# A change to a kernel

A Trainium2 kernel in raw Bass. Each change is traced through the code before it is run; then its result is given, and at the end why.

## The inputs

The reference program's inputs, by name, type and shape:

~~~text
x: float32 [4, 512, 512]
ctx_1024: float32 [4, 512, 256]
g_xattn: float32 [1]
g_ffn: float32 [1]
L0_xattn_in_proj_w: float32 [512, 256]
L0_xattn_conv_w: float32 [512, 4]
L0_xattn_conv_b: float32 [512]
L0_xattn_x_proj_w: float32 [48, 512]
L0_xattn_dt_proj_w: float32 [512, 16]
L0_xattn_dt_proj_b: float32 [512]
L0_xattn_A_log: float32 [512, 16]
L0_xattn_D: float32 [512]
L0_ffn_w_ln1: float32 [512]
L0_ffn_wq: float32 [512, 512]
L0_ffn_bq: float32 [512]
L0_ffn_wk: float32 [512, 512]
L0_ffn_bk: float32 [512]
L0_ffn_wv: float32 [512, 512]
L0_ffn_bv: float32 [512]
L0_ffn_wo: float32 [512, 512]
L0_ffn_w_ln2: float32 [512]
L0_ffn_w_router: float32 [512, 8]
L0_ffn_w_gate_e: float32 [8, 512, 352]
L0_ffn_w_up_e: float32 [8, 512, 352]
L0_ffn_w_down_e: float32 [8, 352, 512]
L0_ffn_w_sh_gate: float32 [512, 1408]
L0_ffn_w_sh_up: float32 [512, 1408]
L0_ffn_w_sh_down: float32 [1408, 512]
L0_ffn_w_sh_eg: float32 [512, 1]
~~~

## The kernel

This version passes the check below. Parts that the changes do not touch are left out, as marked.

~~~python
import numpy as np
from contextlib import ExitStack
import concourse.bass as bass
from concourse import mybir
B, L, H = 4, 512, 512
DC = 256
DI, NS, DR = 512, 16, 16
TAPS = 4
NH, HD = 16, 32
NE, EI = 8, 352
NU = 12
P = 128
T4 = L // P
KC = H // P
HB = 2
TH = HB * T4
CW = [128, 128, 96]
# ... lines 18 to 23 left out
def build(nc, x_in, ctx_in, gates_in, w_in_in, chan_in, xproj_in, dtproj_in, watt_in, bqk_in,
# ... lines 25 to 29 left out
    ds = bass.ds
    SCALE = float(HD) ** -0.5
    ctx = ExitStack()
    with ctx:
        def sem(name):
            return ctx.enter_context(nc.semaphore(name))
# ... lines 36 to 40 left out
        xs = keep("xs", [P, B * T4, H])
        ident = keep("ident", [P, P])
# ... lines 43 to 45 left out
        chan = keep("chan", [P, T4, TAPS + 3 + NS])
# ... lines 47 to 64 left out
        wah = mid("wah", [P, KC, 4 * H], f32r)
# ... lines 66 to 68 left out
        wraw = scn("wraw", [P, 4 * H])
# ... lines 70 to 74 left out
        DL = scn("DL", [P, T4, L])
        DU = scn("DU", [P, T4, L])
        ZS = scn("ZS", [P, T4, L])
        YA = scn("YA", [P, T4, L])
        HS = scn("HS", [P, 2, T4, L])
        GB = scn("GB", [P, 2, T4, L])
        T2, T1 = HS[:, 0], HS[:, 1]
        U2 = GB[:, 0]
        xd = scn("xd", [DR + 2 * NS, L])
        Ct = scn("Ct", [P, T4, NS])
# ... lines 85 to 106 left out
        EX = att("EX", [P, 2, 2, L])
        PT = att("PT", [P, 2, 2, L])
        QB, RC, RS = EX[:, 0], EX[:, 1], PT[:, 0]
        wagain = [t[:].rearrange("p a b l -> p (a b l)") for t in (EX, PT)]
# ... lines 111 to 118 left out
        abn = att("abn", [P, T4, 6])
        amv = att("amv", [P, T4, 2])
# ... lines 121 to 156 left out
        A23 = pb("A23", [P, 2, L])
        A45 = pb("A45", [P, 2, L])
        A67 = pb("A67", [P, 2, L])
        bank = [t[:, k, :] for t in (A01, A23, A45, A67) for k in range(2)]
        Q = bank[0:4]
        DA = bank[4:6]
        HT = bank[6:8]
        SB = [A01, A23]
        PB = A45
        CX, WK = bank[6], bank[7]
        FG, FU, FD = bank[0:2], bank[2:4], bank[4:6]
        EB = bank[6:8]
# ... lines 169 to 172 left out
        const_in = sem("const_in")
        x_in_s = [sem(f"x_loaded{h}") for h in range(2)]
        ctx_in_s = [sem(f"ctx_loaded{h}") for h in range(2)]
        consts = sem("consts")
        scanw_in = [sem(f"scan_weights_loaded{h}") for h in range(2)]
        ddiag_s = sem("ddiag_made")
        rows_made = sem("rows_of_constants_made")
        z_bn, z_mv, z_norm, z_n, z_t, z_done = [sem("z_" + n) for n in
                                                ("stats", "meanvar", "norm", "normed", "tanh", "done")]
        xp_mm, cv_init, cv_tap, u_t, u_done = [sem(n) for n in
                                               ("inproj_ready", "conv_started", "conv_tap", "u_tanh", "u_done")]
        xd_mm, xd_ready, b_stored = sem("xdbl_product"), sem("xdbl_ready"), sem("b_stored")
        bb_in = [sem("b_rows_loaded0"), sem("b_rows_loaded1")]
        ct_mm, ct_ready = sem("c_transposed"), sem("c_ready")
        dt_mm, dt_abs, dt_rel, dt_e, dt_l, dl_done, du_done = [sem("delta_" + n) for n in
                                                               ("product", "abs", "relu", "exp", "log", "done", "times_u")]
        yi_mm, yi_done, zT_ready = sem("du_term_product"), sem("y_started"), sem("z_transposed")
        dA_ready, gb_ready, scan_done = sem("decay_ready"), sem("input_ready"), sem("scan_done")
        hT_ready, y_acc, y_z, x1_done = sem("states_transposed"), sem("y_added"), sem("y_gated"), sem("x1_done")
        wraw_in, wah_done, wal_done = sem("att_weights_loaded"), sem("att_weights_hi"), sem("att_weights_lo")
        attc_in = [sem(f"att_consts_loaded{h}") for h in range(2)]
        rt_split = sem("router_split")
        a_bn, a_mv, a_norm, a_xl, a_hp = [sem("att_" + n) for n in ("stats", "meanvar", "norm", "normed", "scaled")]
        h1_mm, h1_hi, h1_lo = sem("h1_transposed"), sem("h1_hi"), sem("h1_lo")
        v_mm, v_done = sem("v_product"), sem("v_ready")
        qk_mm, qb_ready, rot_mm, rope_c, rope_s, qk_done = [sem(n) for n in
                                                            ("qk_product", "qk_biased", "qk_rotated", "rope_cos", "rope_sin", "qk_ready")]
        s_mm, mx_done, ex_done = sem("scores_ready"), sem("row_max"), sem("probs_ready")
        t_mm, pt_a, pt_b, pv_mm = sem("probs_transposed"), sem("probs_copied_even"), sem("probs_copied_odd"), sem("pv_ready")
        ri_done, p_done, cth_done, ctl_done = [sem(n) for n in
                                               ("row_sum_inverse", "probs_normed", "context_hi", "context_lo")]
        wo_mm, xm_done, xacc_done, sq_done, r2_s, hp2_done = [sem(n) for n in
                                                              ("wo_product", "residual_done", "residual_summed", "square_sum", "rms2", "h2_scaled")]
        h2_mm, hw_done, h2h_done, h2l_done, h2h_kept, h2l_kept, rt_mm, lg_done = [
            sem(n) for n in ("h2_transposed", "h2_weighted", "h2_hi", "h2_lo", "h2_hi_kept", "h2_lo_kept",
                             "router_product", "logits_ready")]
        gt, gt_e, gt_t, att_done = sem("gating_step"), sem("gating_exp"), sem("gating_tanh"), sem("attention_done")
        wg_in, wd_in = sem("gate_up_loaded"), sem("down_loaded")
        wgh_s, wgl_s, wdh_s, wdl_s = sem("gate_up_hi"), sem("gate_up_lo"), sem("down_hi"), sem("down_lo")
        gu_mm, f_t, f_p, f_a, f_ah, f_al = [sem(n) for n in
# ... lines 213 to 218 stand in the diff
        C_G4 = 8
        C4 = 4
        C_X1 = 4
        C_BST = 16
        C_ZT = 1
        C_SC = 8
        C_HT = 8
        C_YA = 4
        C_GB = 4
# ... lines 228 to 231 left out
        NL = 4
        GT = 11 + 4 * TH
        block = ctx.enter_context(nc.Block())
        def beside(unit, before, step, after):
            def run(e, prepare=None):
                for g in range(HB, B):
# ... lines 238 to 242 left out
                    with e.Fori(0, UN - last) as i:
# ... lines 244 to 250 left out
        def column(i, j):
            n = i * (SU // T4) + j // T4
            return slice(n, n + 1) if isinstance(n, int) else ds(n, 1)
        def wait_apart(e, what, value):
            e.wait_ge(const_in, 96)
            e.wait_ge(what, value)
# ... lines 257 to 270 left out
        def _(sp):
# ... lines 272 to 310 left out
            def expert_stage(half):
# ... lines 312 to 321 left out
                else:
# ... lines 323 to 327 left out
                    for g in range(HB, B):
# ... lines 329 to 331 left out
                        sp.wait_ge(xd_ready, g + 1)
                        sp.dma_start(b_scratch[g], exd[DR:DR + NS, :]).then_inc(b_stored, 16)
                        sp.wait_ge(b_stored, 16 * g + 16 + C_BST)
                        with sp.Fori(0, UN) as i:
                            unit(i + (UQ * (g - HB) + UP))
                            for n in range(SU // T4):
                                sp.wait_ge(gb4, T4 * NS * (g - HB) + SU * i + T4 * (n - 2) + T4 + C_G4)
                                sp.dma_start(eBB[:, n % 2, :], b_scratch[g, ds(4 * i + n, 1), :]
                                             .partition_broadcast(P)).then_inc(bb_in[n % 2], 16)
                experts_ended(sp, half)
                sp.dma_start(out[half], xs[:, half * TH:(half + 1) * TH, :]).then_inc(stored, 16)
# ... lines 343 to 348 left out
        def _(pe):
            pe.sem_inc(hT_ready, C_HT)
# ... lines 351 to 355 left out
            def split_product(out_, parts, rhs_parts, n):
                for k in range(n):
                    for j, (a, b) in enumerate(((0, 0), (0, 1), (1, 0))):
                        mm = nc.tensor.matmul(out_, parts[a](k), rhs_parts[b](k),
                                              start=(k == 0 and j == 0), stop=(k == n - 1 and j == 2))
                return mm
            def scan_stage(half):
# ... lines 363 to 365 left out
                    pe.wait_ge(const_in, 96)
                pe.wait_ge(ddiag_s, T4 * (half + 1))
                with pe.Fori(HB * half, HB * half + HB) as g:
                    for et in range(T4):
                        pe.wait_ge(x1_done, T4 * g + et + 1 - T4 + C_X1)
                        for k in range(DC // P):
                            mm = nc.tensor.matmul(Q[et], w_in[:, k, et * P:(et + 1) * P],
# ... lines 373 to 380 stand in the diff
                    wait_apart(pe, xd_ready, g + 1)
                    n3 = DR + 2 * NS
                    for tt in range(T4):
                        mm = nc.tensor.transpose(Q[1][:, tt * n3:(tt + 1) * n3],
                                                 xd[:, tt * P:(tt + 1) * P], ident[0:n3, 0:n3])
                    mm.then_inc(ct_mm, 1)
                    for et in range(T4):
                        if et == 3:
                            pe.wait_ge(ct_ready, g + 1)
# ... lines 390 to 395 stand in the diff
                                                  U2[:, et, tt * P:(tt + 1) * P], ddiag[:, et, :],
                                                  start=True, stop=True)
                        mm.then_inc(yi_mm, 1)
                    pe.wait_ge(z_done, g + 1)
                    for tt in range(T4):
                        pe.wait_ge(yi_done, T4 * g + tt + 1)
                        for rt in range(T4):
                            mm = nc.tensor.transpose(Q[tt][:, rt * P:(rt + 1) * P],
                                                     ZS[:, rt, tt * P:(tt + 1) * P], ident[:])
                        mm.then_inc(zT_ready, 1)
                    with pe.Fori(0, NS // NL) as i:
                        for n in range(NL):
                            step = NS * g + NL * i + n
                            pe.wait_ge(scan_done, T4 * step + T4 + C_SC)
                            for tt in range(T4):
                                pe.wait_ge(y_acc, T4 * step + tt - 1 + C_YA)
                                for et in range(T4):
                                    mm = nc.tensor.transpose(HT[tt % 2][:, et * P:(et + 1) * P],
                                                             HS[:, n % 2, et, tt * P:(tt + 1) * P], ident[:])
                                mm.then_inc(hT_ready, 1)
            def attention_stage(half):
                scan_ended(pe, half)
# ... lines 418 to 425 stand in the diff
                    for k in range(KC):
                        mm = nc.tensor.transpose(bank[k][:, tt * P:(tt + 1) * P],
                                                 hp[:, tt, k * P:(k + 1) * P], ident[:])
                    if tt == T4 - 1:
# ... lines 430 to 435 stand in the diff
                    pe.wait_ge(h1_lo, KC * g + KC)
                    for tt in range(T4):
                        split_product(bank[tt],
                                      [lambda k, w=w: w[:, k, tt * P:(tt + 1) * P] for w in (h1h, h1l)],
                                      [lambda k, w=w: w[:, k, 2 * H:3 * H] for w in (wah, wal)], KC
                                      ).then_inc(v_mm, 1)
                    def product(m):
                        pe.wait_ge(qb_ready, 8 * g + m - 1 + C2)
                        split_product(bank[4 + m % 2],
                                      [lambda k, w=w: w[:, k, m * P:(m + 1) * P] for w in (wah, wal)],
# ... lines 446 to 457 left out
                    def scores(u, a):
                        i, hpair = divmod(u, NH // 2)
                        W = P * (i + 1)
# ... lines 461 to 469 left out
                        mm = nc.tensor.matmul(SB[u % 2][:, a, W - P:W], identb[:], maskb[:],
                                              start=False, stop=True)
                        if a:
                            mm.then_inc(s_mm, 1)
                    def turn(u):
# ... lines 475 to 478 left out
                        for a in range(2):
                            for kb in range(i + 1):
                                mm = nc.tensor.transpose(PB[:, a, kb * P:(kb + 1) * P],
                                                         EX[:, u % 2, a, kb * P:(kb + 1) * P], ident[:])
                        mm.then_inc(t_mm, 1)
                    def weigh(u, a):
# ... lines 485 to 491 left out
                        for kb in range(i + 1):
                            mm = nc.tensor.matmul(CX[r:r + HD, m * P:(m + 1) * P],
# ... lines 494 to 498 left out
                    def finish(i, step):
# ... lines 500 to 507 left out
                        if step == 1:
                            pe.wait_ge(hp2_done, t + 1)
                            for k in range(KC):
                                mm = nc.tensor.transpose(WK[:, k * P:(k + 1) * P],
# ... lines 512 to 540 left out
            def expert_stage(half):
# ... lines 542 to 568 left out
                def before(g, j):
# ... lines 570 to 585 left out
                    if j == 13:
                        wait_apart(pe, xd_ready, g + 1)
                        n3 = DR + 2 * NS
                        for tt in range(T4):
                            mm = nc.tensor.transpose(EB[1][:, tt * n3:(tt + 1) * n3],
# ... lines 591 to 601 left out
                    if j in (26, 27, 28, 29):
# ... lines 603 to 608 left out
                        for et in range(T4):
                            mm = nc.tensor.matmul(EB[tt % 2][:, et * P:(et + 1) * P],
# ... lines 611 to 613 left out
                def step(g, i, j):
# ... lines 615 to 617 left out
                    for tt in range(T4):
                        mm = nc.tensor.transpose(EB[1][:, tt * P:(tt + 1) * P],
                                                 eHS[:, j % 2, tt * P:(tt + 1) * P], ident[:])
                    mm.then_inc(hT_ready, 1)
                def after(g):
                    for tt in range(T4):
                        if tt == 0:
                            pe.wait_ge(scan_done, T4 * NS * (g + 1) + C_SC)
# ... lines 626 to 628 left out
                        for rt in range(T4):
                            mm = nc.tensor.transpose(EB[tt % 2][:, rt * P:(rt + 1) * P],
                                                     eZS[:, rt, tt * P:(tt + 1) * P], ident[:])
                        mm.then_inc(zT_ready, 1)
                if half:
                    with pe.Fori(NU, 2 * NU) as k:
# ... lines 635 to 645 left out
        def _(act):
# ... lines 647 to 649 left out
            def make_consts():
                act.wait_ge(const_in, 96)
                nc.scalar.activation(identb[:], ident[:], ACT.Copy).then_inc(consts, 1)
                nc.scalar.activation(maskb[:], mask[:], ACT.Copy).then_inc(consts, 1)
                nc.scalar.activation(tg[:, 0:2], gates[:], ACT.Tanh).then_inc(consts, 1)
                nc.scalar.activation(aneg[:], chan[:, :, TAPS + 3:], ACT.Exp).then_inc(consts, 1)
                act.wait_ge(consts, 4)
                nc.scalar.activation(aneg[:], aneg[:], ACT.Copy, scale=-1.0).then_inc(consts, 1)
                nc.scalar.activation(tg[:, 2:4], tg[:, 0:2], ACT.Copy, scale=0.5).then_inc(consts, 1)
                nc.scalar.activation(tgq[:], tg[:, 1:2], ACT.Copy, scale=0.25).then_inc(consts, 1)
                act.wait_ge(consts, 7)
            def scan_stage(half):
                if half:
# ... lines 663 to 689 stand in the diff
                    act.wait_ge(ct_mm, g + 1)
                    n3 = DR + 2 * NS
                    nc.scalar.activation(Ct[:], Q[1][:, 0:T4 * n3].rearrange("p (t n) -> p t n", n=n3)[:, :, DR + NS:n3],
                                         ACT.Copy).then_inc(ct_ready, 1)
                    for et in range(T4):
# ... lines 695 to 710 stand in the diff
                            for et in range(T4):
                                act.wait_ge(scan_done, T4 * step + et - 1 + C_SC)
                                nc.scalar.activation(DA[et % 2], DL[:, et, :], ACT.Exp,
                                                     scale=aneg[:, et, ds(NL * i + n, 1)]).then_inc(dA_ready, 1)
            def attention_stage(half):
# ... lines 716 to 725 stand in the diff
                        act.wait_ge(xacc_done, T4 * (g - 1) + tt + 1)
                        act.wait_ge(h2_mm, T4 * (g - 1) + tt + 1)
                    nc.scalar.activation(XL[:, tt, :], xs[:, T4 * g + tt, :], ACT.Identity,
                                         bias=ast[:, 2, tt:tt + 1], scale=ast[:, 1, tt:tt + 1]
                                         ).then_inc(a_xl, 1)
                    act.wait_ge(a_xl, T4 * g + tt + 1)
                    nc.scalar.activation(hp[:, tt, :], XL[:, tt, :], ACT.Copy,
# ... lines 733 to 738 stand in the diff
                    act.wait_ge(h1_mm, g + 1)
                    for k in range(KC):
                        nc.scalar.activation(h1h[:, k, :], bank[k], ACT.Copy, scale=wln[:, 0, k:k + 1]
                                             ).then_inc(h1_hi, 1)
                    for m in range(8):
                        act.wait_ge(qk_mm, 8 * g + m + 1)
                        act.wait_ge(rot_mm, 8 * g + m - 1 + C2)
                        act.wait_ge(rope_c, 8 * g + m - 1 + C2)
                        nc.scalar.activation(QB[:, m % 2, :], bank[4 + m % 2], ACT.Identity,
                                             bias=bqk[:, m:m + 1]).then_inc(qb_ready, 1)
                    def probs(u):
                        i, hpair = divmod(u, NH // 2)
                        W = P * (i + 1)
                        act.wait_ge(mx_done, U0 + u + 1)
                        act.wait_ge(t_mm, U0 + u - 1 + C2)
                        for a in range(2):
                            ins = nc.scalar.activation(EX[:, u % 2, a, 0:W], SB[u % 2][:, a, 0:W], ACT.Exp,
                                                       bias=nm[:, u % 2, a:a + 1],
                                                       accum_out=rs[:, u % 2, a:a + 1])
                        ins.then_inc(ex_done, 1)
                    def copy_even(u):
                        W = P * (u // (NH // 2) + 1)
                        act.wait_ge(t_mm, U0 + u + 1 + C2)
                        act.wait_ge(pv_mm, U0 + u - 1 + C2)
                        nc.scalar.activation(PT[:, u % 2, 0, 0:W], PB[:, 0, 0:W], ACT.Copy).then_inc(pt_a, 1)
                    def finish(i, step):
                        t = T4 * g + i
                        if step == 0:
                            act.wait_ge(pv_mm, U0 + 8 * i + 8 + C2)
                            nc.scalar.activation(cth[:], CX.rearrange("p (k t) -> p k t", k=KC), ACT.Copy
# ... lines 769 to 773 left out
                        if step == 2:
                            act.wait_ge(r2_s, 3 * t + 3)
                            nc.scalar.activation(hp[:, i, :], XL[:, i, :], ACT.Copy,
                                                 scale=r2[:, 1, i:i + 1]).then_inc(hp2_done, 1)
                        if step == 3:
                            act.wait_ge(hw_done, t + 1)
                            nc.scalar.activation(cth[:], hw[:], ACT.Copy).then_inc(h2h_done, 1)
                            nc.scalar.activation(h2h[:, :, ds((g - HB * half) * L + i * P, P)], hw[:], ACT.Copy
# ... lines 782 to 797 left out
            def expert_stage(half):
# ... lines 799 to 808 left out
                def unit(k, place=lambda j: None, more=True):
                    S0 = NG * NCH * k
                    def tanh(s):
                        act.wait_ge(gu_mm, S0 + s + 1 + C1)
                        act.wait_ge(f_p, S0 + s - 1 + C2)
                        nc.scalar.activation(ft[0:CW[s % NCH], s % 2, :], FG[s % 2][0:CW[s % NCH], :], ACT.Tanh,
                                             scale=0.5).then_inc(f_t, 1)
# ... lines 816 to 835 left out
                    for c in range(KC):
                        if more:
                            split(k + 1, c)
                        if c < KC - 1:
                            place(2 * NG * NCH + 1 + c)
                def before(g, j):
                    if j in (2, 4, 6, 8):
                        et = j // 2 - 1
                        act.wait_ge(xp_mm, T4 * g + et + 1)
                        nc.scalar.activation(eDL[:, et, :], EB[et % 2], ACT.Identity,
                                             bias=chan[:, et, TAPS:TAPS + 1],
                                             scale=chan[:, et, TAPS - 1:TAPS]).then_inc(cv_init, 1)
                    if j in (4, 6, 8, 10):
                        et = j // 2 - 2
                        act.wait_ge(cv_tap, 12 * g + 3 * et + 3)
                        nc.scalar.activation(eYA[:, et, :], eDL[:, et, :], ACT.Tanh, scale=0.5).then_inc(u_t4, 1)
                    if j in (7, 9):
                        act.wait_ge(z_norm, 4 * g + 4)
                        for rt in (j - 7, j - 6):
                            nc.scalar.activation(eZS[:, rt, :], xs[:, T4 * g + rt, :], ACT.Identity,
                                                 bias=ezst[:, 3, rt:rt + 1], scale=ezst[:, 1, rt:rt + 1]
                                                 ).then_inc(z_n, 1)
                    if j in (12, 14):
                        act.wait_ge(z_n, T4 * g + T4)
                        act.wait_ge(u_d4, T4 * (g - HB) + T4)
                        nc.scalar.activation(eYA[:, j - 12:j - 10, :], eZS[:, j - 12:j - 10, :], ACT.Tanh,
                                             scale=0.5).then_inc(z_t4, 1)
                    if j == 13:
                        act.wait_ge(xd_mm, g + 1)
                        act.wait_ge(b_stored, 16 * g + C_BST)
                        nc.scalar.activation(exd[:], EB[0][0:DR + 2 * NS, :], ACT.Copy, scale=0.5
                                             ).then_inc(xd_ready, 1)
                    if j == 15:
                        act.wait_ge(ct_mm, g + 1)
                        n3 = DR + 2 * NS
                        nc.scalar.activation(eCt[:], EB[1][:, 0:T4 * n3].rearrange("p (t n) -> p t n", n=n3)
                                             [:, :, DR + NS:n3], ACT.Copy).then_inc(ct_ready, 1)
                    if j in (17, 19, 21, 23):
                        et = (j - 17) // 2
                        act.wait_ge(dt_mm, T4 * g + et + 1)
                        act.wait_ge(z_d4, 2 * (g - HB) + 2)
                        nc.scalar.activation(eYA[:, et, :], EB[et % 2], ACT.Abs,
                                             bias=chan[:, et, TAPS + 1:TAPS + 2]).then_inc(dt_abs, 1)
                    if j == 24:
                        act.wait_ge(dt_abs, T4 * g + T4)
                        nc.scalar.activation(eYA[:], eYA[:], ACT.Exp, scale=-1.0).then_inc(dt_e, 1)
                    if j == 25:
# ... lines 883 to 889 stand in the diff
                    act.wait_ge(scan_done, q + C_SC)
                    nc.scalar.activation(EB[0], eDL[:, j % T4, :], ACT.Exp,
                                         scale=aneg[:, j % T4, column(i, j)]).then_inc(dA_ready, 1)
                for c in range(KC):
                    split(NU * half, c)
                if half:
                    with act.Fori(NU, 2 * NU - 1) as k:
# ... lines 897 to 906 left out
        def _(dve):
            dve.sem_inc(x1_done, C_X1)
            dve.sem_inc(scan_done, C_SC)
            dve.sem_inc(y_acc, C_YA)
# ... lines 911 to 916 left out
            def stats(rows, six, two, s_six, s_two, g):
                for t in range(T4):
                    nc.vector.bn_stats(six[:, t, :], rows[:, ds(T4 * g + t, 1), :]).then_inc(s_six, 1)
                dve.wait_ge(s_six, (T4 + 1) * g + T4)
                nc.vector.memset(tick[:], 0.0).then_inc(s_six, 1)
                for t in range(T4):
                    nc.vector.bn_aggr(two[:, t, :], six[:, t, :]).then_inc(s_two, 1)
            def scan_stage(half):
                if half:
                    experts_ended(dve, half - 1)
                dve.wait_ge(const_in, 96)
                dve.wait_ge(consts, 7)
                dve.wait_ge(x_in_s[half], 16)
                for et in range(T4):
                    nc.vector.tensor_scalar(ddiag[:, et, :], ident[:], chan[:, et, TAPS + 2:TAPS + 3], 0.5,
# ... lines 932 to 979 stand in the diff
                        nc.vector.tensor_tensor(YA[:, tt, :], Q[tt], YA[:, tt, :], ALU.mult).then_inc(y_z, 1)
                    for tt in range(T4):
                        dve.wait_ge(y_z, T4 * g + tt + 1)
                        nc.vector.scalar_tensor_tensor(xs[:, ds(T4 * g + tt, 1), :], YA[:, tt, :], tg[:, 2:3],
                                                       xs[:, ds(T4 * g + tt, 1), :], ALU.mult, ALU.add
                                                       ).then_inc(x1_done, 1)
            def attention_stage(half):
                scan_ended(dve, half)
# ... lines 988 to 999 stand in the diff
                        dve.wait_ge(h1_hi, KC * g + k + 1)
                        nc.vector.scalar_tensor_tensor(h1l[:, k, :], bank[k], wln[:, 0, k:k + 1],
                                                       h1h[:, k, :].bitcast(f32), ALU.mult, ALU.subtract
                                                       ).then_inc(h1_lo, 1)
                    for tt in range(T4):
                        dve.wait_ge(v_mm, T4 * g + tt + 1)
                        nc.vector.tensor_tensor(V[:, tt, :], bank[tt], bvb[:], ALU.add).then_inc(v_done, 1)
                    for m in range(8):
# ... lines 1008 to 1014 left out
                        nc.vector.scalar_tensor_tensor(QK[:, m, :], RC[:, m % 2, :], f, RS[:, m % 2, :],
                                                       ALU.mult, ALU.add).then_inc(qk_done, 1)
                    def row_max(u):
                        W = P * (u // (NH // 2) + 1)
# ... lines 1019 to 1021 left out
                    def norm_probs(u):
                        W = P * (u // (NH // 2) + 1)
# ... lines 1024 to 1026 left out
                        for a in range(2):
                            ins = nc.vector.tensor_scalar(EX[:, u % 2, a, 0:W], EX[:, u % 2, a, 0:W],
                                                          ri[:, u % 2, a:a + 1], None, ALU.mult)
                        ins.then_inc(p_done, 1)
                    def copy_odd(u):
                        W = P * (u // (NH // 2) + 1)
# ... lines 1033 to 1073 left out
            def gating(half):
# ... lines 1075 to 1103 left out
                step_(nc.vector.tensor_tensor(cc[:, 0], cc[:, 0], cc[:, 1], ALU.add))
                dve.wait_ge(gt_t, half + 1)
                step_(nc.vector.tensor_scalar(gs[:, 0, :], gs[:, 3, :], 1.0, tgq[:, 0:1], ALU.add, ALU.mult))
# ... lines 1107 to 1110 left out
            def expert_stage(half):
# ... lines 1112 to 1114 left out
                def unit(k, place=lambda j, late=False: None, more=True):
                    S0 = NG * NCH * k
                    def act_of(s):
# ... lines 1118 to 1120 left out
                        nc.vector.scalar_tensor_tensor(fp[rows, s % 2, :], ft[rows, s % 2, :], 1.0,
                                                       FG[s % 2][rows, :], ALU.add, ALU.mult).then_inc(f_p, 1)
# ... lines 1123 to 1127 left out
                    def add(tt):
                        dve.wait_ge(d_mm, TH * k + tt + 1 + C1)
                        dve.wait_ge(d_acc, TH * k + tt - TH + 1 + C_DA)
                        w = k - NU * half
                        w = slice(w, w + 1) if isinstance(w, int) else ds(w, 1)
                        nc.vector.scalar_tensor_tensor(xs[:, TH * half + tt, :], FD[tt % 2],
                                                       cmb[:, TH * half + tt, w],
                                                       xs[:, TH * half + tt, :], ALU.mult, ALU.add
                                                       ).then_inc(d_acc, 1)
# ... lines 1137 to 1150 stand in the diff
                        place(D0 + n)
                        add(2 * n - 1)
                        add(2 * n)
                        place(D0 + n, True)
                    add(TH - 1)
                def before(g, j, late=False):
                    if not late:
                        return
                    if j < 2:
                        for t in (2 * j, 2 * j + 1):
                            nc.vector.bn_stats(ebn[:, t, :], xs[:, T4 * g + t, :]).then_inc(z_bn, 1)
# ... lines 1162 to 1166 left out
                    if j in (2, 4, 6, 8):
                        et = j // 2 - 1
                        dve.wait_ge(cv_init, T4 * g + et + 1)
                        for sh in range(1, TAPS):
                            if sh > 1:
                                dve.wait_ge(cv_tap, 12 * g + 3 * et + sh - 1)
                            tap = TAPS - 1 - sh
                            nc.vector.scalar_tensor_tensor(eDL[:, et, sh:L], EB[et % 2][:, 0:L - sh],
                                                           chan[:, et, tap:tap + 1], eDL[:, et, sh:L],
                                                           ALU.mult, ALU.add).then_inc(cv_tap, 1)
                    if j in (4, 6, 8, 10):
                        et = j // 2 - 2
                        dve.wait_ge(u_t4, T4 * (g - HB) + et + 1)
                        nc.vector.scalar_tensor_tensor(eDU[:, et, :], eYA[:, et, :], 1.0, eDL[:, et, :],
                                                       ALU.add, ALU.mult).then_inc(u_d4, 1)
                    if j in (13, 15):
                        dve.wait_ge(z_t4, 2 * (g - HB) + (j - 13) // 2 + 1)
                        r = slice(j - 13, j - 11)
                        nc.vector.scalar_tensor_tensor(eZS[:, r, :], eYA[:, r, :], 1.0, eZS[:, r, :],
                                                       ALU.add, ALU.mult).then_inc(z_d4, 1)
                    if j in (17, 19, 21, 23):
                        et = (j - 17) // 2
                        dve.wait_ge(dt_mm, T4 * g + et + 1)
# ... lines 1190 to 1198 stand in the diff
                        nc.vector.tensor_copy(eYA[:, tt, :], EB[tt % 2]).then_inc(yi_done, 1)
                    if j == 31:
                        nc.vector.scalar_tensor_tensor(eDU[:], eDU[:], 0.5, eDL[:], ALU.mult, ALU.mult
                                                       ).then_inc(du_done, 1)
                def step(g, i, j, late=False):
                    q = nth(g, i, j)
                    r = q - T4 * NS * HB
                    if not late:
                        dve.wait_ge(gb4, r + 1 + C_G4)
                        dve.wait_ge(dA_ready, q + 1)
                        dve.wait_ge(hT_ready, q - 1 + C_HT)
                        nc.vector.tensor_tensor_scan(eHS[:, j % 2, :], EB[0], eGB[:, j % 2, :],
                                                     0.0, ALU.mult, ALU.add).then_inc(scan_done, 1)
                    else:
                        dve.wait_ge(hT_ready, q + 1 + C_HT)
                        dve.wait_ge(y4, r - T4 + 1 + C4)
                        et = j % T4
                        for tt in range(T4):
                            ins = nc.vector.scalar_tensor_tensor(eYA[:, tt, et * P:(et + 1) * P],
# ... lines 1218 to 1220 left out
                                                                 ALU.mult, ALU.add)
                        ins.then_inc(y4, 1)
                def first(g):
                    dve.wait_ge(yi_done, T4 * g + T4)
                    dve.wait_ge(du_done, g + 1)
                def after(g):
# ... lines 1227 to 1231 left out
                    for tt in range(T4):
                        dve.wait_ge(y_z, T4 * g + tt + 1)
                        nc.vector.scalar_tensor_tensor(xs[:, T4 * g + tt, :], eYA[:, tt, :], tg[:, 2:3],
                                                       xs[:, T4 * g + tt, :], ALU.mult, ALU.add
                                                       ).then_inc(x1_done, 1)
                if half:
                    with dve.Fori(NU, 2 * NU) as k:
                        unit(k)
                else:
                    for et in range(T4):
                        nc.vector.tensor_scalar(eddiag[:, et, :], ident[:], chan[:, et, TAPS + 2:TAPS + 3], 0.5,
# ... lines 1243 to 1404 left out
    chan = np.concatenate([a["L0_xattn_conv_w"], a["L0_xattn_conv_b"][:, None], a["L0_xattn_dt_proj_b"][:, None],
                           a["L0_xattn_D"][:, None], a["L0_xattn_A_log"]], axis=1)
# ... lines 1407 to 1451 left out
~~~

## The check

Each version is built for the chip and then run in the instruction-level simulator with its race detector on. The run must end, and the outputs must be finite and agree with the reference within bounds. A version can fail by a data race, a semaphore race, a deadlock, NaN or inf, wrong values, a read of memory that it has not written, or a refusal by the build. The simulator fills memory that was never written with NaN and refuses most reads of bytes that still belong to an earlier tile.

## Change 1, to the kernel above

~~~diff
--- before.py
+++ after.py
@@ -213,6 +213,7 @@
                                             ("gate_up_product", "gate_tanh", "gate_done", "act_ready", "act_hi", "act_lo")]
         d_mm, d_acc, stored = sem("down_product"), sem("down_added"), sem("out_stored")
         z_t4, z_d4, u_t4, u_d4 = [sem(n) for n in ("z_tanh_part", "z_done_part", "u_tanh_part", "u_done_part")]
+        dt_l4, dl4 = sem("delta_log_part"), sem("delta_done_part")
         gb4, y4 = sem("input_part_ready"), sem("y_part_added")
         watt_in_s = [sem("att_weights_loaded_even"), sem("att_weights_loaded_odd")]
         wah2, wal2 = sem("att_weights_hi_again"), sem("att_weights_lo_again")
@@ -373,8 +374,8 @@
                                                   cT[:, ds(g - HB * half, 1), k, :],
                                                   start=(k == 0), stop=(k == DC // P - 1))
                         mm.then_inc(xp_mm, 1)
-                    pe.wait_ge(u_done, g + 1)
                     for et in range(T4):
+                        pe.wait_ge(u_done, T4 * g + et + 1)
                         mm = nc.tensor.matmul(Q[0][0:DR + 2 * NS, :], xproj[:, et, :], U2[:, et, :],
                                               start=(et == 0), stop=(et == T4 - 1))
                     mm.then_inc(xd_mm, 1)
@@ -390,6 +391,7 @@
                         nc.tensor.matmul(Q[(et + 2) % T4], dtproj[:, et * P:(et + 1) * P], xd[0:DR, :],
                                          start=True, stop=True).then_inc(dt_mm, 1)
                     pe.wait_ge(dt_rel, T4 * g + T4)
+                    pe.wait_ge(dt_abs, T4 * g + T4)
                     for tt in range(T4):
                         for et in range(T4):
                             mm = nc.tensor.matmul(Q[tt][:, et * P:(et + 1) * P],
@@ -418,8 +420,6 @@
                 pe.wait_ge(attc_in[half], 80)
                 pe.wait_ge(consts, 7)
                 pe.wait_ge(rt_split, 2 * (half + 1))
-                if half:
-                    pe.wait_ge(wal2, KC)
                 def turn_rows(g, tt):
                     pe.wait_ge(ex_done, 32 * g + C2)
                     pe.wait_ge(a_hp, T4 * g + tt + 1)
@@ -430,6 +430,8 @@
                         mm.then_inc(h1_mm, 1)
                 for tt in range(T4):
                     turn_rows(HB * half, tt)
+                if half:
+                    pe.wait_ge(wal2, KC)
                 for g in range(HB * half, HB * half + HB):
                     U0 = 32 * g
                     pe.wait_ge(h1_hi, KC * g + KC)
@@ -663,27 +665,23 @@
                     experts_ended(act, half - 1)
                 act.wait_ge(x_in_s[half], 16)
                 with act.Fori(HB * half, HB * half + HB) as g:
+                    for et in range(T4):
+                        act.wait_ge(xp_mm, T4 * g + et + 1)
+                        nc.scalar.activation(T1[:, et, :], Q[et], ACT.Identity,
+                                             bias=chan[:, et, TAPS:TAPS + 1],
+                                             scale=chan[:, et, TAPS - 1:TAPS]).then_inc(cv_init, 1)
                     act.wait_ge(z_norm, 4 * g + 4)
                     act.wait_ge(zT_ready, T4 * g + C_ZT)
                     for rt in range(T4):
                         nc.scalar.activation(ZS[:, rt, :], xs[:, ds(T4 * g + rt, 1), :], ACT.Identity,
                                              bias=zst[:, 3, rt:rt + 1], scale=zst[:, 1, rt:rt + 1]
                                              ).then_inc(z_n, 1)
+                    for et in range(T4):
+                        act.wait_ge(cv_tap, 12 * g + 3 * et + 3)
+                        nc.scalar.activation(T2[:, et, :], T1[:, et, :], ACT.Tanh, scale=0.5).then_inc(u_t, 1)
                     act.wait_ge(z_n, T4 * g + T4)
+                    act.wait_ge(u_done, T4 * g + T4)
                     nc.scalar.activation(T2, ZS[:], ACT.Tanh, scale=0.5).then_inc(z_t, 1)
-                    for et in range(T4):
-                        act.wait_ge(xp_mm, T4 * g + et + 1)
-                        nc.scalar.activation(T1[:, et, :], Q[et], ACT.Identity,
-                                             bias=chan[:, et, TAPS:TAPS + 1],
-                                             scale=chan[:, et, TAPS - 1:TAPS]).then_inc(cv_init, 1)
-                    for c in range(KC // HB):
-                        act.wait_ge(wraw_in, 16 * ((KC // HB) * g + c + 1))
-                        nc.scalar.activation(wah[:, ds((g - HB * half) * (KC // HB) + c, 1), :], wraw[:],
-                                             ACT.Copy).then_inc(wah_done, 1)
-                        if c == 0:
-                            act.wait_ge(cv_tap, 12 * g + 12)
-                            act.wait_ge(z_done, g + 1)
-                            nc.scalar.activation(T2, T1, ACT.Tanh, scale=0.5).then_inc(u_t, 1)
                     act.wait_ge(xd_mm, g + 1)
                     act.wait_ge(b_stored, 16 * g + C_BST)
                     nc.scalar.activation(xd[:], Q[0][0:DR + 2 * NS, :], ACT.Copy, scale=0.5).then_inc(xd_ready, 1)
@@ -695,16 +693,16 @@
                         act.wait_ge(dt_mm, T4 * g + et + 1)
                         nc.scalar.activation(T1[:, et, :], Q[(et + 2) % T4], ACT.Abs,
                                              bias=chan[:, et, TAPS + 1:TAPS + 2]).then_inc(dt_abs, 1)
-                        nc.scalar.activation(DL[:, et, :], Q[(et + 2) % T4], ACT.Relu,
-                                             bias=chan[:, et, TAPS + 1:TAPS + 2]).then_inc(dt_rel, 1)
                     act.wait_ge(dt_abs, T4 * g + T4)
                     nc.scalar.activation(T1, T1, ACT.Exp, scale=-1.0).then_inc(dt_e, 1)
                     act.wait_ge(dt_e, g + 1)
-                    nc.scalar.activation(T1, T1, ACT.Ln, bias=1.0).then_inc(dt_l, 1)
-                    for tt in range(T4):
-                        act.wait_ge(yi_mm, T4 * g + tt + 1)
-                        nc.scalar.activation(YA[:, tt, :], Q[tt], ACT.Copy).then_inc(yi_done, 1)
-                    act.wait_ge(dl_done, g + 1)
+                    for et in range(T4):
+                        nc.scalar.activation(T1[:, et, :], T1[:, et, :], ACT.Ln, bias=1.0).then_inc(dt_l4, 1)
+                    for c in range(KC // HB):
+                        act.wait_ge(wraw_in, 16 * ((KC // HB) * g + c + 1))
+                        nc.scalar.activation(wah[:, ds(g * (KC // HB) + c, 1), :], wraw[:],
+                                             ACT.Copy).then_inc(wah_done, 1)
+                    act.wait_ge(dl4, T4 * g + T4)
                     with act.Fori(0, NS // NL) as i:
                         for n in range(NL):
                             step = NS * g + NL * i + n
@@ -716,10 +714,6 @@
                 scan_ended(act, half)
                 act.wait_ge(attc_in[half], 80)
                 nc.scalar.activation(rth[:], rtw[:], ACT.Copy).then_inc(rt_split, 1)
-                if half:
-                    for c in range(KC):
-                        act.wait_ge(watt_in_s[c % 2], 16 * (c // 2 + 1))
-                        nc.scalar.activation(wah[:, c, :], wagain[c % 2], ACT.Copy).then_inc(wah2, 1)
                 def norm_rows(g, tt):
                     act.wait_ge(a_norm, 8 * g + 8)
                     if g % HB:
@@ -733,6 +727,10 @@
                                          scale=ast[:, 6, tt:tt + 1]).then_inc(a_hp, 1)
                 for tt in range(T4):
                     norm_rows(HB * half, tt)
+                if half:
+                    for c in range(KC):
+                        act.wait_ge(watt_in_s[c % 2], 16 * (c // 2 + 1))
+                        nc.scalar.activation(wah[:, c, :], wagain[c % 2], ACT.Copy).then_inc(wah2, 1)
                 for g in range(HB * half, HB * half + HB):
                     U0 = 32 * g
                     more = g % HB < HB - 1
@@ -883,7 +881,7 @@
                         act.wait_ge(dt_e, g + 1)
                         nc.scalar.activation(eYA[:], eYA[:], ACT.Ln, bias=1.0).then_inc(dt_l, 1)
                 def first(g):
-                    act.wait_ge(dl_done, g + 1)
+                    act.wait_ge(dl_done, g + 1 - HB)
                     act.wait_ge(yi_done, T4 * g + T4)
                 def step(g, i, j):
                     q = nth(g, i, j)
@@ -932,48 +930,62 @@
                                             ALU.mult, ALU.mult).then_inc(ddiag_s, 1)
                 with dve.Fori(HB * half, HB * half + HB) as g:
                     stats(xs, bn6, mv, z_bn, z_mv, g)
-                    dve.wait_ge(z_t, g + 1)
-                    nc.vector.scalar_tensor_tensor(ZS[:], T2, 1.0, ZS[:], ALU.add, ALU.mult).then_inc(z_done, 1)
-                    for j in range(TAPS - 1):
-                        sh = TAPS - 1 - (TAPS - 2 - j)
-                        tap = TAPS - 1 - sh
-                        for et in range(T4):
-                            if j == 0:
-                                dve.wait_ge(cv_init, T4 * g + et + 1)
-                            else:
-                                dve.wait_ge(cv_tap, 12 * g + T4 * (j - 1) + et + 1)
+                    for et in range(T4):
+                        dve.wait_ge(cv_init, T4 * g + et + 1)
+                        for sh in range(1, TAPS):
+                            if sh > 1:
+                                dve.wait_ge(cv_tap, 12 * g + 3 * et + sh - 1)
+                            tap = TAPS - 1 - sh
                             nc.vector.scalar_tensor_tensor(T1[:, et, sh:L], Q[et][:, 0:L - sh],
                                                            chan[:, et, tap:tap + 1], T1[:, et, sh:L],
                                                            ALU.mult, ALU.add).then_inc(cv_tap, 1)
-                    dve.wait_ge(u_t, g + 1)
-                    nc.vector.scalar_tensor_tensor(U2, T2, 1.0, T1, ALU.add, ALU.mult).then_inc(u_done, 1)
-                    dve.wait_ge(dt_l, g + 1)
-                    nc.vector.tensor_tensor(DL[:], DL[:], T1, ALU.add).then_inc(dl_done, 1)
-                    dve.wait_ge(dl_done, g + 1)
-                    nc.vector.scalar_tensor_tensor(DU[:], U2, 0.5, DL[:], ALU.mult, ALU.mult).then_inc(du_done, 1)
+                    for et in range(T4):
+                        dve.wait_ge(u_t, T4 * g + et + 1)
+                        nc.vector.scalar_tensor_tensor(U2[:, et, :], T2[:, et, :], 1.0, T1[:, et, :],
+                                                       ALU.add, ALU.mult).then_inc(u_done, 1)
+                    dve.wait_ge(z_t, g + 1)
+                    nc.vector.scalar_tensor_tensor(ZS[:], T2, 1.0, ZS[:], ALU.add, ALU.mult).then_inc(z_done, 1)
+                    for et in range(T4):
+                        dve.wait_ge(dt_mm, T4 * g + et + 1)
+                        nc.vector.tensor_scalar(DL[:, et, :], Q[(et + 2) % T4], chan[:, et, TAPS + 1:TAPS + 2],
+                                                0.0, ALU.add, ALU.max).then_inc(dt_rel, 1)
+                    for tt in range(T4):
+                        dve.wait_ge(yi_mm, T4 * g + tt + 1)
+                        nc.vector.tensor_copy(YA[:, tt, :], Q[tt]).then_inc(yi_done, 1)
+                    for et in range(T4):
+                        dve.wait_ge(dt_l4, T4 * g + et + 1)
+                        nc.vector.tensor_tensor(DL[:, et, :], DL[:, et, :], T1[:, et, :], ALU.add).then_inc(dl4, 1)
+                    for et in range(T4):
+                        dve.wait_ge(dl4, T4 * g + et + 1)
+                        ins = nc.vector.scalar_tensor_tensor(DU[:, et, :], U2[:, et, :], 0.5, DL[:, et, :],
+                                                             ALU.mult, ALU.mult)
+                    ins.then_inc(du_done, 1)
                     wait_apart(dve, yi_done, T4 * g + T4)
-                    with dve.Fori(0, NS // NL) as i:
-                        def scans(n):
-                            step = NS * g + NL * i + n
-                            dve.wait_ge(gb_ready, step + 1 + C_GB)
-                            dve.wait_ge(hT_ready, T4 * step - T4 + C_HT)
-                            for et in range(T4):
-                                dve.wait_ge(dA_ready, T4 * step + et + 1)
-                                nc.vector.tensor_tensor_scan(HS[:, n % 2, et, :], DA[et % 2], GB[:, n % 2, et, :],
-                                                             0.0, ALU.mult, ALU.add).then_inc(scan_done, 1)
-                        def sums(n):
-                            step = NS * g + NL * i + n
-                            for tt in range(T4):
-                                dve.wait_ge(hT_ready, T4 * step + tt + 1 + C_HT)
-                                dve.wait_ge(y_acc, T4 * step + tt - T4 + 1 + C_YA)
-                                nc.vector.scalar_tensor_tensor(YA[:, tt, :], HT[tt % 2],
-                                                               Ct[:, tt, ds(NL * i + n, 1)], YA[:, tt, :],
-                                                               ALU.mult, ALU.add).then_inc(y_acc, 1)
-                        scans(0)
-                        for n in range(1, NL):
-                            scans(n)
-                            sums(n - 1)
-                        sums(NL - 1)
+                    def scans(i, n):
+                        step = NS * g + NL * i + n
+                        dve.wait_ge(gb_ready, step + 1 + C_GB)
+                        dve.wait_ge(hT_ready, T4 * step - T4 + C_HT)
+                        for et in range(T4):
+                            dve.wait_ge(dA_ready, T4 * step + et + 1)
+                            nc.vector.tensor_tensor_scan(HS[:, n % 2, et, :], DA[et % 2], GB[:, n % 2, et, :],
+                                                         0.0, ALU.mult, ALU.add).then_inc(scan_done, 1)
+                    def sums(i, n):
+                        step = NS * g + NL * i + n
+                        for tt in range(T4):
+                            dve.wait_ge(hT_ready, T4 * step + tt + 1 + C_HT)
+                            dve.wait_ge(y_acc, T4 * step + tt - T4 + 1 + C_YA)
+                            nc.vector.scalar_tensor_tensor(YA[:, tt, :], HT[tt % 2],
+                                                           Ct[:, tt, ds(NL * i + n, 1)], YA[:, tt, :],
+                                                           ALU.mult, ALU.add).then_inc(y_acc, 1)
+                    scans(0, 0)
+                    with dve.Fori(0, NS // NL - 1) as i:
+                        for n in range(NL):
+                            scans(i, n + 1)
+                            sums(i, n)
+                    for n in range(NL):
+                        if n < NL - 1:
+                            scans(NS // NL - 1, n + 1)
+                        sums(NS // NL - 1, n)
                     for tt in range(T4):
                         dve.wait_ge(y_acc, T4 * NS * g + T4 * (NS - 1) + tt + 1 + C_YA)
                         dve.wait_ge(zT_ready, T4 * g + tt + 1 + C_ZT)
@@ -988,12 +1000,12 @@
                 dve.wait_ge(attc_in[half], 80)
                 dve.wait_ge(rt_split, 2 * half + 1)
                 nc.vector.tensor_tensor(rtl[:], rtw[:], rth[:].bitcast(f32), ALU.subtract).then_inc(rt_split, 1)
+                stats(xs, abn, amv, a_bn, a_mv, HB * half)
                 if half:
                     for c in range(KC):
                         dve.wait_ge(wah2, c + 1)
                         nc.vector.tensor_tensor(wal[:, c, :], wagain[c % 2], wah[:, c, :].bitcast(f32),
                                                 ALU.subtract).then_inc(wal2, 1)
-                stats(xs, abn, amv, a_bn, a_mv, HB * half)
                 for g in range(HB * half, HB * half + HB):
                     U0 = 32 * g
                     for k in range(KC):
@@ -1137,14 +1149,14 @@
                     for s in range(NG * NCH):
                         place(2 * s)
                         if s:
+                            place(2 * s - 1, True)
                             act_of(s - 1)
-                            place(2 * s - 1, True)
                         place(2 * s + 1)
                         place(2 * s, True)
                     D0 = 2 * NG * NCH
                     place(D0)
+                    place(D0 - 1, True)
                     act_of(NG * NCH - 1)
-                    place(D0 - 1, True)
                     add(0)
                     place(D0, True)
                     for n in range(1, T4):
@@ -1190,9 +1202,9 @@
                         nc.vector.tensor_scalar(eDL[:, et, :], EB[et % 2], chan[:, et, TAPS + 1:TAPS + 2], 0.0,
                                                 ALU.add, ALU.max).then_inc(dt_rel, 1)
                     if j == 26:
-                        dve.wait_ge(dt_l, g + 1)
+                        dve.wait_ge(dt_l, g + 1 - HB)
                         nc.vector.tensor_tensor(eDL[:], eDL[:], eYA[:], ALU.add).then_inc(dl_done, 1)
-                        dve.wait_ge(dl_done, g + 1)
+                        dve.wait_ge(dl_done, g + 1 - HB)
                     if j in (27, 28, 29, 30):
                         tt = j - 27
                         dve.wait_ge(yi_mm, T4 * g + tt + 1)
~~~

### Trace

1. Hunks in order.
 - (a) New semaphores `dt_l4`, `dl4`.
 - (b) PE: the `u_done` wait moves inside the xproj loop (bank `Q[0]`, `U2`).
 - (c) PE: extra `dt_abs` wait before the yi matmuls into `Q[tt]`.
 - (d) PE attention: `wal2` wait moves after the first `turn_rows`.
 - (e) ACT scan: conv start first, per-`et` tanh, z tanh last; `T1`, `T2`, `ZS`.
 - (f) ACT scan: Relu and yi copies go, Ln is split, `wah` copies come after it with index `g * (KC // HB) + c`, and `dl4` replaces `dl_done`.
 - (g) ACT attention: the `wah2` refill moves after `norm_rows`.
 - (h) Expert ACT: `dl_done` target drops by HB.
 - (i) DVE scan: taps grouped by `et`; relu, yi copy, DL and DU per tile; scans rotated across the `Fori`.
 - (j) DVE attention: `stats` moves before `wal2`.
 - (k) DVE `unit`: late places move before `act_of`.
 - (l) Expert DVE: `dt_l`, `dl_done` targets drop by HB.

2. Counts. `u_done` now rises 4 per g; PE waits 1..4 at g=0 and 5..8 at g=1. `u_t` rises 4 per g, matched by `T4 * g + et + 1`. `cv_tap` rises 12 per g: tile 0 reaches 3, tile 3 reaches 12; ACT waits 3, 6, 9, 12. DVE waits for `12*g+3*et+sh-1`, so et=1, sh=2 waits for 4, the value after its own first tap. `dt_l4` and `dl4` rise 4 per g. `dl_done` and `dt_l` now begin in the expert stage, where g=2 needs 1 and g=3 needs 2; `g + 1 - HB` gives those. `dt_e` stays once per g in both stages, so its unchanged waits are right.

3. Does the new `wah` index leave the tile? The printed expert code runs g in `range(HB, B)` with its own tiles, and its target `g + 1` for `dt_e`, which both stages raise, assumes that the printed scan loop covers only g=0,1. Then the index is 0..3 in a tile of KC=4, the same as before. The call site is left out, but this counter agrees only with that reading.

4. Early write of `T1`, which is `HS[:, 1]`. At g=1 ACT writes it after `xp_mm` >= 5. The last HS readers are PE transposes of g=0, before that matmul in PE order. The Trainium skill's TensorE page says matmuls start and complete in program order, so they have finished. The HS writes by DVE scans were waited for by PE through `scan_done`. DVE's reads of `T1` precede those scans on a strict FIFO queue. `T2` is covered by the same chain.

5. May xproj open `Q[0]` after only one u tile? `u_done` >= 4g+1 follows `u_t` 4g+1, which follows `cv_tap` 12g+3, the last tap read of `Q[0]`; `cv_init` of tile 0 came earlier. Moreover DVE issues all taps before the first u. Later tiles only accumulate into `Q[0]`, each after its own `U2` write. The ct transposes into `Q[1]` follow all four.

6. Aliases within one g. Tanh of u writes `T2`; z tanh overwrites it only after `act.wait_ge(u_done, T4 * g + T4)`, when DVE has read T2 and T1. That wait also covers the later Abs write to `T1`. DVE reads z's T2 after `z_t`, then scan 0 overwrites `HS[:, 0]` behind DVE's own wait for `yi_done`. Ln on `T1` precedes `dt_l4`, which DVE awaits before reading it and before scan 1 overwrites `HS[:, 1]`.

7. Relu on DVE: DL is written from `Q[(et + 2) % T4]` after `dt_mm`, while ACT may read the same bank for Abs. Is that a conflict for the check? On silicon the PSUM page calls simultaneous reads by two engines a collision. The passing expert code has this exact pair: DVE's `tensor_scalar` from `EB[et % 2]` and ACT's Abs, both behind only `dt_mm`. That is direct evidence that the detector accepts two unordered reads. Writes matter: yi overwrites `Q[tt]` only after both `dt_rel` and the new `dt_abs`. The relu operands are one PSUM tensor, an SBUF `[P, 1]` scalar and an SBUF output: legal.

8. DL, DU, YA, U2. DL's earlier readers on another engine are ACT's dA exps; DVE took `dA_ready` for all of them before the next g. DU's reader behind `gb_ready` is likewise finished. YA is now written by DVE itself. `U2` is `GB[:, 0]`; PE's yi read finishes before `yi_mm`, which DVE awaits before DU, so `du_done` implies PE has finished with U2. The single `du_done` sits on the fourth DU, and VectorE is strict FIFO. The input-stage lines that consume it are left out.

9. Cycle in the new scan order? ACT: conv starts, ZS, u tanh, wait `u_done`, z tanh, xd, Ct, Abs, Exp, Ln, wah, wait `dl4`. DVE: stats, taps, u, z, relu, yi, DL, DU. Relu needs `dt_mm`, hence `xd_ready`, after z tanh, which needs DVE's earlier stats, taps and u. yi needs relu and Abs. DL needs Ln, before the wah copies. The moved wah copies wait for `wraw_in`; the operations before them need no product of this g's wah in printed code. No cycle closes.

10. Rotated scans. `scans(0, 0)` is step 0. Loop i=0: scans 1..4, sums 0..3; i=1: scans 5..8; i=2: scans 9..12, sums 8..11; tail: scans 13..15, sums 12..15. That is sixteen each. `scans(i, 4)` uses slot 0, correct for step 4i+4. Scan 4 waits `hT_ready` >= 20 at g=0, base 8 plus 12, so steps 0..2 are transposed, freeing slot 0. Step 2's transposes need y additions up to step 2, tt=1; sums(2) does not follow scan 4, since the order is scan 3, sums 2, scan 4, sums 3. Step 3's transposes then wait for `scan_done` 24, already issued. `dA_ready` depends on scans alone. The integer `ds(12 + n, 1)` is fine: `stats` already passes an integer g to `ds`.

11. Attention, half 1. DVE stats now precede `wah2`; ACT normalises then refills; PE transposes then waits `wal2`. None of these needs its successor. PE's bank writes wait for `a_hp`, which follows ACT's use of normalised statistics, so DVE and ACT expert reads are over. The v product still comes after `wal2`, covering wah and wal. The first XL and abn writes come earlier, behind `scan_ended` and `attc_in`; the body of `scan_ended` is left out.

12. Expert order. Late place 2s-1 now precedes `act_of(s-1)`. For s=5 the late step 9 awaits PE's transpose of step 9, and that awaits scan 9, issued in the previous pass, and y of step 8, also done there. Scan 10 already preceded `act_of(4)`, so ACT's part is unaffected. A hang would require PE to wait for `act_of(s-1)` before placing step 2s-1; PE's unit lines are left out. Two places per gate chunk suggest otherwise, but this is not closed by a printed line.

13. Weighing. No printed line gives a fault. The riskiest new access is ACT's early `T1` write over HS, closed by `act.wait_ge(xp_mm, T4 * g + et + 1)` and TensorE order. The remaining risk is a hang through step 12's unseen PE order, merely possible. Forecast: a pass.

Verdict before the run: it passes the check (chance of passing: 80 in 100).

### Result

The version failed with a data race.

~~~text
PsumBankConflict: PSUM bank conflict (core 0): Activation READ(A23) and the earlier DVE READ(A23) both use PSUM bank 2, partitions 0-31, and nothing orders them: the earlier instruction is DVE instruction #31 and engine Activation is only synchronized with DVE instructions through #29.
Prior Instruction I-9974 : DVE TensorScalarPtr wait:S[delta_product]>=R[DVE_tmp_9881] out=[dt.float32@DL_set:[[2048, 128], [1, 512]]] in=[dt.float32@A23_set:[[1024, 128], [1, 512]], dt.float32@chan_set+5:[[92, 128], [1, 1]], 0] op0=AluOpType.add reverse0=False op1=AluOpType.max reverse1=False apply_transpose=False is_tensor_scalar_addr=False is_scalar_tensor_tensor=False is_tensor_tensor_scan=False negate_second_output=False  update:S[delta_relu]++1
Current Instruction I-7361 : ACT Activation wait:S[delta_product]>=R[Activation_tmp_7282] out=[dt.float32@HS_set+2048:[[4096, 128], [1, 512]]] in=[dt.float32@A23_set:[[1024, 128], [1, 512]], dt.float32@chan_set+5:[[92, 128], [1, 1]], 1, 0] func=ActivationFunctionType.Abs  update:S[delta_abs]++1
~~~

## Trying a fix

Step 7 names this pair but wrongly clears it. DVE #31, the relu into `DL`, read A23's bank 2 (`Q[2]`, so et=0); ACT's Abs into `T1` then read it, and Activation knows DVE only through #29. Both wait for `delta_product` alone. The change set this off by moving relu from ACT, where queue order sufficed, to DVE. The detector refuses two unordered reads of one PSUM bank × quadrant by two engines, so a repair can order them. Waiting for `dt_abs`, T4 * g + et + 1, on DVE does that tile by tile; Abs already waited for `dt_mm`, so the product stays covered. The expert relu has the same bare wait, and its late place now precedes `act_of(s - 1)`, which likely ordered it before. The same target mends it.

~~~diff
--- before.py
+++ after.py
@@ -947,5 +947,5 @@
                     nc.vector.scalar_tensor_tensor(ZS[:], T2, 1.0, ZS[:], ALU.add, ALU.mult).then_inc(z_done, 1)
                     for et in range(T4):
-                        dve.wait_ge(dt_mm, T4 * g + et + 1)
+                        dve.wait_ge(dt_abs, T4 * g + et + 1)
                         nc.vector.tensor_scalar(DL[:, et, :], Q[(et + 2) % T4], chan[:, et, TAPS + 1:TAPS + 2],
                                                 0.0, ALU.add, ALU.max).then_inc(dt_rel, 1)
@@ -1199,5 +1199,5 @@
                     if j in (17, 19, 21, 23):
                         et = (j - 17) // 2
-                        dve.wait_ge(dt_mm, T4 * g + et + 1)
+                        dve.wait_ge(dt_abs, T4 * g + et + 1)
                         nc.vector.tensor_scalar(eDL[:, et, :], EB[et % 2], chan[:, et, TAPS + 1:TAPS + 2], 0.0,
                                                 ALU.add, ALU.max).then_inc(dt_rel, 1)
~~~

Each relu now follows the Abs of its own tile, and `dt_abs` rises once per tile in both stages, so the targets are reached. In the scan stage Abs needs no relu first. In the expert stage, DVE's scan at place 2s already needs ACT's place 2s before `act_of(s - 1)`, so waiting for ACT's place 2s-1 there should close no cycle. The left-out unit lines and a second hidden fault remain the risk; a pass is likelier than not. Chance of passing: 77 in 100.

The patched version passed the check.

The run confirms that the patch cures the reported conflict and still ends without a deadlock (patched version not run on a chip). Relu gives up starting before its tile's Abs, while Abs of the next tile may still overlap it. The expert hunk was not tested alone, so it is not proven necessary. "likely ordered it before" and the forecast about ACT's places rest on left-out unit lines.

## Why change 1 failed

Rule: two engines may not access one PSUM bank × quadrant unordered, reads included. The message and the Trainium skill's PSUM page both say so. A wait that both engines share orders each behind the matmul, not behind the other.

In the kernel before the change, `Abs` and `Relu` here both ran on ACT, one engine's queue.

A chip would be harmed where the reads overlap: the PSUM page measured ScalarE-read against VectorE-read raising `PSUM_COLLISION` (status 1004), with mostly wrong data.

The trace in hindsight. Step 7 found the exact pair and the PSUM page's rule, then closed on "That is direct evidence that the detector accepts two unordered reads". It assumed that the expert pair was unordered because both name `dt_mm`. Its "both behind only `dt_mm`" is also not exact: the printed expert `Abs` waits for `z_d4` too, which DVE raises before its relus, so that wait does not put `Abs` behind the relu. A pass shows only that something ordered that pair or that the checker did not object. Printed code pointed to the first: in the passing `unit`, `act_of(s - 1)` stood before `place(2 * s - 1, True)`, so DVE's late relu at the odd place j=17 came after an `act_of` of the same unit, whose input `ft` ACT writes. Such a chain may have ordered the relu after Abs; the lines of ACT's unit and of `act_of` that would show it are left out.

Step 12 then tested the swap of those two lines only for a hang, not for the order it may have removed; whether the expert pair then raced, no run shows.

Step 13's "No printed line gives a fault" falls with step 7. Step 12's open hang did not materialise: the patched version ran to its end and keeps the new order.

To carry over. When work on a PSUM bank moves from one engine to another, check that the two engines' accesses to one bank × quadrant, reads included, are ordered by a semaphore, directly or through a chain, not merely released by the same one. A similar pair that passes elsewhere is no proof until its own ordering has been found.
